# A change to a kernel

A Trainium2 kernel in raw Bass for eight cores. Each change is traced through the code before it is run; then its result is given, and at the end why.

## The inputs

From the reference program:

~~~python
kernel_name = 'mk_seq_preln_d1_jaxref_1024_432f44'
def setup_inputs(seed: int = 0):
    np.random.seed(seed)
    _w = jnp.asarray
    def _L0_attn_setup():
        import jax, jax.numpy as jnp
        import numpy as np
        B, T, D = (4, 4096, 1024)
        def _rmsnorm(y, w):
            return y * jax.lax.rsqrt(jnp.mean(y * y, axis=-1, keepdims=True) + 1e-06) * w
        key = jax.random.key(seed)
        ks = jax.random.split(key, 6)
        std = np.sqrt(2.0 / D).astype(np.float32)
        return {'x': jax.random.normal(ks[0], (B, T, D), dtype=jnp.float32), 'Wr': jax.random.normal(ks[1], (D, D), dtype=jnp.float32) * std, 'Wk': jax.random.normal(ks[2], (D, D), dtype=jnp.float32) * std, 'Wv': jax.random.normal(ks[3], (D, D), dtype=jnp.float32) * std, 'Wo': jax.random.normal(ks[4], (D, D), dtype=jnp.float32) * std, 'decay': jnp.ones((D,), dtype=jnp.float32) * 0.99, 'ln_w': jnp.ones((D,), dtype=jnp.float32)}
    _L0_attn_in = _L0_attn_setup()
    def _L0_ffn_setup():
        import jax, jax.numpy as jnp
        import numpy as np
        ALPHA = 1.0
        key = jax.random.key(seed)
        ks = jax.random.split(key, 7)
        B, S, IN, OUT = (8, 8192, 1024, 1024)
        RANK, DDIM, UDIM = (4, 100, 50)
        return {'hidden_states': jax.random.normal(ks[0], (B, S, IN), dtype=jnp.float32), 'W': jax.random.normal(ks[1], (OUT, IN), dtype=jnp.float32) * 0.02, 'b': jax.random.normal(ks[2], (OUT,), dtype=jnp.float32) * 0.02, 'lora_down': jax.random.normal(ks[3], (RANK, DDIM), dtype=jnp.float32) * 0.1, 'lora_up': jax.random.normal(ks[4], (UDIM, RANK), dtype=jnp.float32) * 0.1, 'down_aux': jax.random.normal(ks[5], (DDIM, IN), dtype=jnp.float32) * 0.03, 'up_aux': jax.random.normal(ks[6], (OUT, UDIM), dtype=jnp.float32) * 0.03}
    _L0_ffn_in = _L0_ffn_setup()
    _d = {
        "L0_attn_x": _L0_attn_in["x"],
        "L0_attn_Wr": _L0_attn_in["Wr"],
        "L0_attn_Wk": _L0_attn_in["Wk"],
        "L0_attn_Wv": _L0_attn_in["Wv"],
        "L0_attn_Wo": _L0_attn_in["Wo"],
        "L0_attn_decay": _L0_attn_in["decay"],
        "L0_attn_ln_w": _L0_attn_in["ln_w"],
        "L0_ffn_W": _L0_ffn_in["W"],
        "L0_ffn_b": _L0_ffn_in["b"],
        "L0_ffn_lora_down": _L0_ffn_in["lora_down"],
        "L0_ffn_lora_up": _L0_ffn_in["lora_up"],
        "L0_ffn_down_aux": _L0_ffn_in["down_aux"],
        "L0_ffn_up_aux": _L0_ffn_in["up_aux"],
    }
    _x0 = _d["L0_attn_x"]
    _d["L0_attn_x"] = jax.random.normal(jax.random.fold_in(jax.random.key(seed), 1), (4, 4096, 1024), dtype=_x0.dtype)
    del _x0
    return _d
~~~

## The kernel

This version passes the check below. Parts that the changes do not touch are left out, as marked.

~~~python
import numpy as np
import contextlib
import ml_dtypes
import concourse.bass as bass
import concourse.mybir as mybir
from concourse.bass_utils import run_bass_kernel_spmd
F32 = mybir.dt.float32
BF16 = mybir.dt.bfloat16
AF = mybir.ActivationFunctionType
ALU = mybir.AluOpType
B, T, D = 4, 4096, 1024
HALF = 2048
LN_CAP = 23.025850929940457
NP, NO, NG = 16, 32, 16
def build_nc():
# ... lines 16 to 18 left out
    x_own = dram("x_own", [HALF, D])
    x_pre = dram("x_pre", [HALF, D])
# ... lines 21 to 31 left out
    id_h = nc.dram_tensor("ident", [128, 128], BF16, kind="ExternalInput").ap()
    out_h = dram("out", [HALF, D], kind="ExternalOutput")
    with contextlib.ExitStack() as stk:
        def sb(name, shape, dtype):
            return stk.enter_context(nc.sbuf_tensor(name, shape, dtype))
        def sem(name):
            return stk.enter_context(nc.semaphore(name))
        WK = sb("WK", [128, 8192], BF16)
        WV = sb("WV", [128, 8192], BF16)
        WR = sb("WR", [128, 8192], BF16)
        WO = sb("WO", [128, 8192], BF16)
# ... lines 43 to 49 stand in the diff
        XR = [sb(f"XR{k}", [128, D], F32) for k in range(2)]
        ET = [sb(f"ET{k}", [128, 1024], F32) for k in range(2)]
        KP = sb("KP", [128, 1024], F32)
        STA = [sb(f"STA{k}", [128, 512], F32) for k in range(2)]
        TH = [sb(f"TH{k}", [128, 512], F32) for k in range(2)]
        iota = sb("iota", [128, 1024], F32)
# ... lines 56 to 61 stand in the diff
        lnd = sb("lnd", [128, 8], F32)
        nld = sb("nld", [128, 8], F32)
        cE = sb("cE", [128, 8], F32)
        tb = sb("tb", [128, 4], F32)
        bpre = sb("bpre", [128, 16], F32)
        bown = sb("bown", [128, 32], F32)
        acc = sb("acc", [128, 16], F32)
        carry = sb("carry", [128, 8], F32)
        kc_ = sb("kconst", [128, 4], F32)
        bn = sb("bn", [128, 4 * 12], F32)
# ... lines 72 to 80 left out
        PS = stk.enter_context(nc.psum_tensor("PS", [128, 8 * 512], F32))
        da = yT[0:100, 4096:5120]
        m1 = yT[0:4, 5120:6144]
        uaT = yT[0:50, 6144:7168]
        m2 = yT[0:50, 7168:8192]
        d_cst = sem("d_cst")
        d_x = [sem(f"d_x{k}") for k in range(8)]
        d_wk = [sem(f"d_wk{k}") for k in range(8)]
        d_wv = [sem(f"d_wv{k}") for k in range(8)]
        d_wr = [sem(f"d_wr{k}") for k in range(8)]
        d_wf = [sem(f"d_wf{k}") for k in range(2)]
        d_wo = [sem(f"d_wo{k}") for k in range(2)]
# ... lines 93 to 105 stand in the diff
        v_bn2, v_mv2, v_ve2 = sem("v_bn2"), sem("v_mv2"), sem("v_ve2")
        v_sq = sem("v_sq")
        v_uk, v_uv = sem("v_uk"), sem("v_uv")
        v_car = sem("v_car")
        v_st, v_cc, v_y = sem("v_st"), sem("v_cc"), sem("v_y")
        v_ss, v_x1, v_oa, v_out = sem("v_ss"), sem("v_x1"), sem("v_oa"), sem("v_out")
# ... lines 112 to 118 stand in the diff
        g_inv = sem("g_inv")
        block = stk.enter_context(nc.Block())
        def bank(k, n=1):
            return PS[:, k * 512:(k + n) * 512]
        def lnT_chunk(c):
            q, r = (c // 4) % 4, c % 4
# ... lines 125 to 131 stand in the diff
            return yT[:, o:o + 512]
        def y_chunk(g, m):
            o = ((g // 4) % 2) * 4096 + m * 512 + (g % 4) * 128
            return yT[:, o:o + 128]
        def x_tile(c):
            if c < 8:
                return (XT + X1 + XR)[c]
            return XT[(c - 8) % 3]
        def x_sem(c):
            if c < 8:
                return d_x[c], 16
            return d_x[(c - 8) % 3], 16 * ((c - 8) // 3 + 2)
# ... lines 144 to 156 stand in the diff
        def kp_own(i):
            return KP[:, (i % 2) * 512:(i % 2 + 1) * 512]
# ... lines 159 to 254 stand in the diff
                    ins = e.matmul(psum[:, h * 256:(h + 1) * 256],
                                   W[:, m * 1024 + kc * 128:m * 1024 + (kc + 1) * 128],
                                   lnT[:, o:o + 256], start=(kc == 0), stop=(kc == 7))
                return ins
            def proj(psum, W, m, q):
                for kc in range(8):
                    o = (q % 4) * 4096 + kc * 512
                    ins = e.matmul(psum, W[:, m * 1024 + kc * 128:
                                           m * 1024 + (kc + 1) * 128],
                                   lnT[:, o:o + 512], start=(kc == 0), stop=(kc == 7))
                return ins
            def k_bank(n):
# ... lines 267 to 295 stand in the diff
            proj(bank(3), WK, 1, 1).then_inc(p_k, 1)
            proj(bank(7), WV, 1, 1).then_inc(p_v, 1)
            for n in range(2, NP):
                blk, m = n // 8, n % 8
                if n < 8:
                    e.wait_ge(d_wk[m], 16)
                if n == 8:
                    block_ready(2)
                e.wait_ge(v_uk, n - 1)
                proj(bank(k_bank(n)), WK, m, 2 * blk)
                if n == 8:
                    for c in turns_of(n):
                        turn(c)
                    e.wait_ge(v_uv, n)
                    proj(bank(v_bank(n)), WV, m, 2 * blk)
                    block_ready(3)
                proj(bank(k_bank(n) + 1), WK, m, 2 * blk + 1).then_inc(p_k, 1)
                if n < 8:
                    e.wait_ge(d_wv[m], 16)
                if n != 8:
                    for c in turns_of(n):
                        turn(c)
                    e.wait_ge(v_uv, 1 if n == 2 else n)
                    proj(bank(v_bank(n)), WV, m, 2 * blk)
                proj(bank(v_bank(n) + 1), WV, m, 2 * blk + 1).then_inc(p_v, 1)
            def low_rank(k):
                pair = 2 if k % 2 == 0 else 4
                if k == 0:
                    e.wait_ge(v_uk, 16)
                    e.wait_ge(d_lora, 64)
                elif k == 1:
                    e.wait_ge(v_uv, 16)
                    e.wait_ge(v_m, 1)
                elif k == 2:
                    e.wait_ge(v_m, 2)
                else:
                    e.wait_ge(v_m, k - 1)
                for j in range(2):
                    cols = slice(j * 512, (j + 1) * 512)
                    if k == 0:
                        ins = e.matmul(bank(pair + j)[0:4, :], ldT[:], da[:, cols],
                                       start=True, stop=True)
                    elif k == 1:
                        ins = e.matmul(bank(pair + j)[0:50, :], luT[:], m1[:, cols],
                                       start=True, stop=True)
                    else:
                        kc = k - 2
                        ins = e.matmul(bank(pair + j),
                                       m2[:, kc * 128:(kc + 1) * 128],
                                       uaT[:, cols], start=True, stop=True)
# ... lines 346 to 356 stand in the diff
                if g == 0:
                    e.wait_ge(g_wo, 8)
                    e.wait_ge(v_m, 10)
                elif g == 13:
                    e.wait_ge(v_uv, 16 + NO)
                elif g >= 14:
                    e.wait_ge(v_x1, g - 1)
                else:
                    e.wait_ge(v_x1, g)
                o = o_bank(g)
                for m in range(8):
                    for j in range(2):
                        ins = e.matmul(bank(o + j), y_chunk(g, m),
                                       WO[:, m * 1024 + j * 512:
                                          m * 1024 + (j + 1) * 512],
# ... lines 372 to 402 stand in the diff
                if b == 0:
                    e.wait_ge(d_wr[m], 16)
                if i >= 1:
                    e.wait_ge(a_th, i)
                proj(bank(0), WR, m, 4 + b).then_inc(p_r, 1)
                if b == 0:
                    for k in ((0,), (1,), (2,), (3,), (4,), (5,), (6, 7), (8, 9))[m]:
# ... lines 410 to 430 stand in the diff
            def stats(c):
                s, n = x_sem(c)
                e.wait_ge(s, n)
                o = (c % 4) * 12
                x = x_tile(c)
                if c >= 4:
                    e.wait_ge(v_mv, c - 3)
                e.bn_stats(bn[:, o:o + 6], x[:, 0:512]).then_inc(v_bn, 1)
                e.bn_stats(bn[:, o + 6:o + 12], x[:, 512:1024]).then_inc(v_bn, 1)
                e.wait_ge(v_bn, 2 * c + 2)
                e.bn_aggr(mv[:, 2 * c:2 * c + 2], bn[:, o:o + 12]).then_inc(v_mv, 1)
                e.wait_ge(v_mv, c + 1)
                e.tensor_scalar_add(ve[:, c:c + 1], mv[:, 2 * c + 1:2 * c + 2], 1e-5
# ... lines 444 to 449 stand in the diff
            e.tensor_scalar_add(e8[:], e8[:], 1.0).then_inc(v_pro, 1)
            e.wait_ge(v_pro, 1)
            e.reciprocal(dec[:], e8[:]).then_inc(v_pro, 1)
            e.wait_ge(v_pro, 2)
            e.tensor_scalar_max(dec[:], dec[:], 1e-7).then_inc(v_pro, 1)
            for b in range(4):
                e.tensor_scalar_add(tb[:, b:b + 1], cst[:, 17:18], 512.0 * b
                                    ).then_inc(v_pro, 1)
            for c in range(5, 8):
                stats(c)
# ... lines 460 to 464 left out
            for b in range(4):
                e.tensor_scalar(bown[:, 8 * b:8 * b + 8], lnd[:], tb[:, b:b + 1],
                                LN_CAP, ALU.mult, ALU.add).then_inc(v_pro, 1)
            for n in range(NP):
# ... lines 469 to 475 left out
                e.scalar_tensor_tensor(KP[:], ET[n % 2][:], cE[:, m:m + 1],
                                       bank(2 * (n % 2), 2), ALU.min, ALU.mult
                                       ).then_inc(v_uk, 1)
                stats(8 + n)
                e.wait_ge(p_v, n + 1)
                e.wait_ge(v_uk, n + 1)
                e.scalar_tensor_tensor(KP[:], KP[:], 1.0, bank(6 if n == 1 else 4, 2),
                                       ALU.mult, ALU.mult,
# ... lines 484 to 487 left out
            e.tensor_scalar(carry[:], carry[:], cst[:, 16:17], None, ALU.mult
                            ).then_inc(v_car, 1)
            def low_rank(k):
                pair = 2 if k % 2 == 0 else 4
                e.wait_ge(p_m, k + 1)
                if k == 0:
                    e.tensor_copy(m1, bank(pair, 2)[0:4, :]).then_inc(v_m, 1)
                elif k == 1:
                    e.tensor_copy(m2, bank(pair, 2)[0:50, :]).then_inc(v_m, 1)
                else:
                    kc = k - 2
                    e.wait_ge(d_wf[kc % 2], 16 * (kc // 2 + 1))
                    e.tensor_tensor(WF[:, kc * 1024:(kc + 1) * 1024],
                                    wf_stage[kc % 2][:], bank(pair, 2), ALU.add
                                    ).then_inc(v_m, 1)
            def gate(i):
                b, m = i // 8, i % 8
                e.wait_ge(a_th, i + 1)
                e.wait_ge(v_st, i + 1)
                if b >= 2:
                    e.wait_ge(p_o, 4 * (b - 1))
                e.scalar_tensor_tensor(y_tile(b, m), TH[i % 2][:], 1.0,
                                       STA[i % 2][:], ALU.add, ALU.mult
                                       ).then_inc(v_y, 1)
                e.tensor_copy(carry[:, m:m + 1], STA[i % 2][:, 511:512]
                              ).then_inc(v_cc, 1)
            def sum_squares(g):
                e.wait_ge(p_s, g + 1)
# ... lines 516 to 522 stand in the diff
                e.tensor_scalar(sqe[:, g:g + 1], ssq[:, g:g + 1], 1.0 / 1024.0, 4e-6,
                                ALU.mult, ALU.add).then_inc(v_sq, 1)
# ... lines 525 to 536 stand in the diff
                e.bn_stats(bn[:, o:o + 6], x1[:, 0:512]).then_inc(v_bn2, 1)
                e.bn_stats(bn[:, o + 6:o + 12], x1[:, 512:1024]).then_inc(v_bn2, 1)
                e.wait_ge(v_bn2, 2 * g + 2)
                e.bn_aggr(mv[:, 64 + 2 * g:66 + 2 * g], bn[:, o:o + 12]
                          ).then_inc(v_mv2, 1)
                e.wait_ge(v_mv2, g + 1)
# ... lines 543 to 557 stand in the diff
                e.wait_ge(p_k, 16 + i + 1)
                e.wait_ge(a_e, 16 + i + 1)
                e.scalar_tensor_tensor(kp_own(i), e_own(i), 1.0, bank(6),
                                       ALU.min, ALU.mult).then_inc(v_uk, 1)
                if i > done:
                    gate(done)
                    done += 1
                e.wait_ge(p_v, 16 + i + 1)
                e.wait_ge(v_uk, 16 + i + 1)
                e.tensor_tensor(kp_own(i), kp_own(i), bank(7), ALU.mult
                                ).then_inc(v_uv, 1)
                e.wait_ge(v_uv, 16 + i + 1)
                if b == 0:
                    e.wait_ge(v_car, 2)
                else:
                    e.wait_ge(v_cc, i - 7)
                e.tensor_tensor_scan(out=STA[i % 2][:],
                                     data0=dec[:, m:m + 1].to_broadcast([128, 512]),
                                     data1=kp_own(i), initial=carry[:, m:m + 1],
                                     op0=ALU.mult, op1=ALU.add).then_inc(v_st, 1)
# ... lines 578 to 624 stand in the diff
                e.activation(out=lnc_of(c)[:], in_=x_tile(c)[:], func=AF.Identity,
                             bias=nb[:, c:c + 1], scale=rs[:, c:c + 1]
                             ).then_inc(a_ap, 1)
# ... lines 628 to 634 stand in the diff
            def decay_prefix(n):
                blk, m = n // 8, n % 8
                if n >= 2:
                    e.wait_ge(v_uk, n - 1)
                e.activation(out=ET[n % 2][:], in_=iota[:], func=AF.Exp,
                             scale=nld[:, m:m + 1],
                             bias=bpre[:, n:n + 1]).then_inc(a_e, 1)
            def decay_own(i):
                m = i % 8
                if i < 4:
                    e.wait_ge(v_uk, 15 + i // 2)
                else:
                    e.wait_ge(v_uk, 16 + i - 3)
                e.activation(out=e_own(i), in_=iota[:, 0:512], func=AF.Exp,
                             scale=lnd[:, m:m + 1],
                             bias=bown[:, i:i + 1]).then_inc(a_e, 1)
            def tanh(i):
                e.wait_ge(p_r, i + 1)
                if i >= 2:
                    e.wait_ge(v_y, i - 1)
                e.activation(out=TH[i % 2][:], in_=bank(0), func=AF.Tanh, scale=0.5
# ... lines 656 to 675 stand in the diff
                    e.activation(out=e8[:], in_=cst[:, 0:8], func=AF.Exp, scale=-1.0
                                 ).then_inc(a_pro, 1)
                if c == 5:
                    e.wait_ge(v_pro, 3)
                    e.activation(out=lnd[:], in_=dec[:], func=AF.Ln
                                 ).then_inc(a_pro, 1)
                    e.wait_ge(a_pro, 2)
                    e.activation(out=cE[:], in_=lnd[:], func=AF.Exp, scale=2047.0,
                                 bias=kc_[:, 0:1]).then_inc(a_pro, 1)
            evacuate(7)
            e.wait_ge(g_init, 1)
            e.wait_ge(v_pro, 10)
            decay_prefix(0)
            decay_prefix(1)
            for n in range(NP):
# ... lines 691 to 697 stand in the diff
                    for c in turns_of(n):
                        evacuate(c)
            e.wait_ge(v_pro, 14)
            decay_own(0)
# ... lines 702 to 723 stand in the diff
                if c == 0:
                    e.wait_ge(v_kc, 2)
                e.tensor_tensor(rs[:, c:c + 1], ve[:, c:c + 1], kc_[:, 2:3], ALU.pow
                                ).then_inc(g_rs, 1)
                e.wait_ge(g_rs, c + 1)
                e.tensor_scalar(nb[:, c:c + 1], mv[:, 2 * c:2 * c + 1],
                                rs[:, c:c + 1], -1.0, ALU.mult, ALU.mult
                                ).then_inc(g_nb, 1)
            def rsqrt_gate(g):
                e.wait_ge(v_sq, g + 1)
                e.tensor_tensor(inv[:, g:g + 1], sqe[:, g:g + 1], kc_[:, 2:3], ALU.pow
                                ).then_inc(g_inv, 1)
            def rsqrt_second(g):
                c = 32 + g
                e.wait_ge(v_ve2, g + 1)
                e.tensor_tensor(rs[:, c:c + 1], ve[:, c:c + 1], kc_[:, 2:3], ALU.pow
                                ).then_inc(g_rs2, 1)
                e.wait_ge(g_rs2, g + 1)
                e.tensor_scalar(nb[:, c:c + 1], mv[:, 2 * c:2 * c + 1],
                                rs[:, c:c + 1], -1.0, ALU.mult, ALU.mult
                                ).then_inc(g_nb2, 1)
# ... lines 745 to 750 stand in the diff
            weights(WK, Wk_h, 1, d_wk)
            rsqrt_first(1)
            weights(WV, Wv_h, 1, d_wv)
            rsqrt_first(2)
            e.iota(iota[:], pattern=[[1, 1024]], base=0, channel_multiplier=0,
                   allow_small_or_imprecise_dtypes=True).then_inc(g_init, 1)
            for m in range(2, 7):
                rsqrt_first(m + 1)
                weights(WK, Wk_h, m, d_wk)
                weights(WV, Wv_h, m, d_wv)
            weights(WK, Wk_h, 7, d_wk)
            weights(WV, Wv_h, 7, d_wv)
            def wf_load(kc):
                if kc >= 2:
                    e.wait_ge(v_m, 2 + kc - 1)
# ... lines 766 to 776 left out
            e.wait_ge(a_ap, 8)
            for c in range(8, 24):
                rsqrt_first(c)
                if 14 <= c < 22:
                    weights(WR, Wr_h, c - 14, d_wr)
                if 15 <= c < 23:
                    wo_load(c - 15)
                if c >= 16:
                    kc = c - 16
                    e.wait_ge(d_wo[kc % 2], 16 * (kc // 2 + 1))
                    if kc == 0:
                        e.wait_ge(d_cst, 16)
                    e.tensor_scalar(WO[:, kc * 1024:(kc + 1) * 1024],
                                    wo_stage[kc % 2][:], cst[:, 8 + kc:9 + kc], None,
                                    ALU.mult).then_inc(g_wo, 1)
            wf_load(0)
            wf_load(1)
            e.dma_start(out=bb[:], in_=b_h.broadcast_to((128, D))).then_inc(d_bb, 16)
            wf_load(2)
            rsqrt_first(24)
            wf_load(3)
            wf_load(4)
            rsqrt_first(25)
            wf_load(5)
            wf_load(6)
# ... lines 802 to 812 stand in the diff
        block.scalar(scalar_program)
        block.gpsimd(gpsimd_program)
    return nc
_nc_cache = None
def kernel(**inputs):
    global _nc_cache
    def arr(name):
        return np.ascontiguousarray(np.asarray(inputs[name], dtype=np.float32))
    def by_feature(w):
        return np.ascontiguousarray(
# ... lines 823 to 826 left out
    shared = {
# ... lines 828 to 837 left out
        "ident": np.eye(128, dtype=ml_dtypes.bfloat16),
# ... lines 839 to 841 left out
    if _nc_cache is None:
# ... lines 843 to 845 left out
    for cid in range(8):
# ... lines 847 to 852 left out
        in_maps.append(dict(
            shared, cst=cst,
            x_own=np.ascontiguousarray(x[b, h * HALF:(h + 1) * HALF]),
            x_pre=np.ascontiguousarray(x[b, 0:HALF])))
# ... lines 857 to 862 left out
~~~

## The check

Each version is built for the chip and then run in the instruction-level simulator with its race detector on. The run must end, and the outputs must be finite and agree with the reference within bounds. A version can fail by a data race, a semaphore race, a deadlock, NaN or inf, wrong values, a read of memory that it has not written, or a refusal by the build. The simulator fills memory that was never written with NaN and refuses most reads of bytes that still belong to an earlier tile.

## Change 1, to the kernel above

~~~diff
--- before.py
+++ after.py
@@ -43,7 +43,7 @@
         WF = sb("WF", [128, 8192], BF16)
         lnT = sb("lnT", [128, 4 * 8 * 512], BF16)
         yT = sb("yT", [128, 2 * 8 * 512], BF16)
-        ln2T = sb("ln2T", [128, 3 * 8 * 128], BF16)
+        ln2T = sb("ln2T", [128, 2 * 8 * 128], BF16)
         lnc = [sb(f"lnc{k}", [128, D], BF16) for k in range(4)]
         XT = [sb(f"XT{k}", [128, D], F32) for k in range(3)]
         X1 = [sb(f"X1_{k}", [128, D], F32) for k in range(3)]
@@ -56,6 +56,7 @@
         bb = sb("bb", [128, D], F32)
         ident = sb("ident_t", [128, 128], BF16)
         junk = sb("junk", [128, 128], F32)
+        warm = sb("warm", [128, 512], BF16)
         cst = sb("cst_t", [128, 24], F32)
         e8 = sb("e8", [128, 8], F32)
         dec = sb("dec", [128, 8], F32)
@@ -93,13 +94,11 @@
         d_lora = sem("d_lora")
         d_bb = sem("d_bb")
         d_id = sem("d_id")
-        d_T = [sem(f"d_T{k}") for k in range(4)]
-        d_T2 = [sem(f"d_T2_{k}") for k in range(3)]
-        d_xr = [sem(f"d_xr{k}") for k in range(2)]
-        d_st = [sem(f"d_st{k}") for k in range(3)]
+        d_xr = [sem(f"d_xr{k}") for k in range(4)]
+        d_st = [sem(f"d_st{k}") for k in range(5)]
         p_k, p_v, p_r = sem("p_k"), sem("p_v"), sem("p_r")
         p_s, p_o, p_f, p_m = sem("p_s"), sem("p_o"), sem("p_f"), sem("p_m")
-        p_t = sem("p_t")
+        p_t, p_t2 = sem("p_t"), sem("p_t2")
         v_pro = sem("v_pro")
         v_kc = sem("v_kc")
         v_bn, v_mv, v_ve = sem("v_bn"), sem("v_mv"), sem("v_ve")
@@ -112,7 +111,8 @@
         v_m = sem("v_m")
         a_pro = sem("a_pro")
         a_e, a_th = sem("a_e"), sem("a_th")
-        a_ap, a_ev, a_ap2 = sem("a_ap"), sem("a_ev"), sem("a_ap2")
+        a_ap, a_ev = sem("a_ap"), sem("a_ev")
+        a_ap2, a_ev2 = sem("a_ap2"), sem("a_ev2")
         g_init = sem("g_init")
         g_wo = sem("g_wo")
         g_rs, g_nb, g_rs2, g_nb2 = sem("g_rs"), sem("g_nb"), sem("g_rs2"), sem("g_nb2")
@@ -125,7 +125,7 @@
             v = lnT[:, q * 4096:(q + 1) * 4096].rearrange("p (k t) -> p k t", k=8)
             return v[:, :, r * 128:(r + 1) * 128]
         def ln2T_chunk(g):
-            s = g % 3
+            s = g % 2
             return ln2T[:, s * 1024:(s + 1) * 1024].rearrange("p (k t) -> p k t", k=8)
         def y_tile(b, m):
             o = (b % 2) * 4096 + m * 512
@@ -144,13 +144,15 @@
         def lnc_of(c):
             return lnc[c % 4] if c < 24 else lnc[c % 2]
         def turn_bank(c):
-            k = (1, 5, 3, 7)[c % 4] if c < 8 else 6 + c % 2
-            return PS[:, k * 512:(k + 1) * 512].bitcast(BF16)
+            k = (1, 5, 3, 7)[c % 4] if c < 8 else 6 + c % 2 if c < 23 else 1
+            return bank(k).bitcast(BF16)
         def turns_of(n):
             return {3: (8, 9), 4: (10,), 5: (11,), 6: (12,), 7: (13, 14), 8: (15,),
-                    9: (16,), 10: (17,), 11: (18,), 12: (19,)}.get(n, ())
-        def d_T_count(c):
-            return 16 * (c // 4 - 4)
+                    }.get(n, (7 + n,) if n > 8 else ())
+        def own_chunk(i):
+            if i == 0:
+                return 23
+            return 24 + i // 2 if i < 16 and i % 2 == 1 else None
         def e_own(i):
             s = i % 4
             return ET[s // 2][:, (s % 2) * 512:(s % 2 + 1) * 512]
@@ -159,96 +161,106 @@
         def o_bank(g):
             return 6 if g in (13, 15) else 2
         def f_bank(g):
-            return 0 if g == 14 else 4
+            return {13: 2, 15: 6}.get(g, 4)
+        def sq_place(g):
+            return bank(4 if g <= 12 else 0)[:, 0:128]
+        def x1_of(g):
+            return {14: XT[2], 15: KP}.get(g, X1[g % 3])
+        def xr_of(g):
+            return XT[g - 14] if g >= 14 else XR[g % 2]
+        def xr_sem(g):
+            return (d_xr[g - 12], 16) if g >= 14 else (d_xr[g % 2], 16 * (g // 2 + 1))
+        def st_sem(g):
+            return d_st[g - 11] if g >= 14 else d_st[g % 3]
         wf_stage = (X1[0], X1[1])
         wo_stage = (X1[2], XR[1])
         def sync_program(e):
-            def transpose_chunk(c):
-                e.wait_ge(a_ap, c + 1)
-                if c >= 24:
-                    e.wait_ge(d_T[c % 4], d_T_count(c - 4))
-                e.wait_ge(p_v, 8 if c < 24 else 16)
-                e.dma_start_transpose(lnT_chunk(c), lnc_of(c)[:]
-                                      ).then_inc(d_T[c % 4], 16)
-            def transpose_second(g):
-                e.wait_ge(a_ap2, g + 1)
-                if g >= 3:
-                    e.wait_ge(p_f, g - 2)
-                    e.wait_ge(d_T2[g % 3], 16 * (g // 3))
-                e.dma_start_transpose(ln2T_chunk(g), lnc[2 + g % 2][:]
-                                      ).then_inc(d_T2[g % 3], 16)
+            def x_load(c):
+                src = x_pre if c < 16 else x_own
+                r = c % 16
+                e.dma_start(out=x_tile(c)[:], in_=src[r * 128:(r + 1) * 128, :]
+                            ).then_inc(x_sem(c)[0], 16)
+            def x_next(c):
+                e.wait_ge(a_ap, c - 3 if c < 11 else c - 2)
+                x_load(c)
             def residual(g):
-                if g == 0:
-                    e.wait_ge(a_ap, 7)
-                elif g == 1:
+                if g == 1:
                     e.wait_ge(g_wo, 8)
-                else:
+                elif 2 <= g < 14:
                     e.wait_ge(v_x1, g - 1)
-                e.dma_start(out=XR[g % 2][:], in_=x_own[g * 128:(g + 1) * 128, :]
-                            ).then_inc(d_xr[g % 2], 16)
+                elif g >= 14:
+                    e.wait_ge(a_ap, 32)
+                e.dma_start(out=xr_of(g)[:], in_=x_own[g * 128:(g + 1) * 128, :]
+                            ).then_inc(xr_sem(g)[0], 16)
             def store(g):
                 e.wait_ge(v_out, g + 1)
-                e.dma_start(out=out_h[g * 128:(g + 1) * 128, :], in_=X1[g % 3][:]
-                            ).then_inc(d_st[g % 3], 16)
-            def x_load(c):
-                e.dma_start(out=x_tile(c)[:], in_=x_pre[c * 128:(c + 1) * 128, :]
-                            ).then_inc(x_sem(c)[0], 16)
+                e.dma_start(out=out_h[g * 128:(g + 1) * 128, :], in_=x1_of(g)[:]
+                            ).then_inc(st_sem(g), 16)
             e.dma_start(out=cst[:], in_=cst_h).then_inc(d_cst, 16)
             x_load(0)
             e.dma_start(out=ident[:], in_=id_h).then_inc(d_id, 16)
             x_load(2)
+            e.wait_ge(d_x[0], 16)
             x_load(4)
+            e.wait_ge(d_x[2], 16)
             x_load(6)
-            for c in range(8, 11):
-                e.wait_ge(a_ap, c - 3)
-                x_load(c)
-            for c in range(20, 24):
-                transpose_chunk(c)
+            for c in range(8, 28):
+                x_next(c)
             residual(0)
-            for k in range(4):
-                transpose_chunk(24 + k)
+            x_next(28)
             residual(1)
+            for c in range(29, 32):
+                x_next(c)
             for g in range(12):
-                if g < 4:
-                    transpose_chunk(28 + g)
                 residual(g + 2)
-                transpose_second(g)
                 if g >= 1:
                     store(g - 1)
-            transpose_second(12)
-            store(11)
-            residual(14)
-            transpose_second(13)
-            residual(15)
-            transpose_second(14)
-            store(12)
-            transpose_second(15)
-            store(13)
-            store(14)
-            store(15)
-            e.wait_ge(d_st[0], 16 * 6)
+                if g in (6, 7):
+                    residual(g + 8)
+            for g in range(11, 15):
+                store(g)
+            for j in range(2):
+                cols = slice(j * 512, (j + 1) * 512)
+                e.wait_ge(v_out, 16 + j)
+                e.dma_start(out=out_h[15 * 128:16 * 128, cols], in_=x1_of(15)[:, cols]
+                            ).then_inc(st_sem(15), 16)
+            e.wait_ge(d_st[0], 16 * 5)
             e.wait_ge(d_st[1], 16 * 5)
-            e.wait_ge(d_st[2], 16 * 5)
+            e.wait_ge(d_st[2], 16 * 4)
+            e.wait_ge(d_st[3], 16)
+            e.wait_ge(d_st[4], 32)
         def tensor_program(e):
             def block_ready(q):
-                if q < 5:
-                    e.wait_ge(a_ev, 4 * q + 4)
-                else:
-                    for r in range(4):
-                        e.wait_ge(d_T[r], d_T_count(4 * q + r))
+                e.wait_ge(a_ev, 4 * q + 4)
             def turn(c):
                 e.wait_ge(a_ap, c + 1)
                 if c == 0:
                     e.wait_ge(d_id, 16)
                 if 4 <= c < 8:
                     e.wait_ge(a_ev, c - 3)
-                elif c >= 8:
+                elif 8 <= c < 23:
                     e.wait_ge(v_uv, 2)
                     e.wait_ge(a_ev, c - 1)
+                elif c == 23:
+                    e.wait_ge(v_uk, 16)
+                else:
+                    e.wait_ge(a_ev, c)
+                    if c >= 29:
+                        e.wait_ge(a_ev2, c - 29)
                 for k in range(8):
                     ins = e.transpose(turn_bank(c)[:, k * 128:(k + 1) * 128],
                                       lnc_of(c)[:, k * 128:(k + 1) * 128], ident[:])
                 ins.then_inc(p_t, 1)
+            def turn_second(g):
+                e.wait_ge(a_ap2, g + 1)
+                e.wait_ge(a_ev, min(29 + g, 32))
+                if g >= 1:
+                    e.wait_ge(a_ev2, g)
+                src = lnc[2 + g % 2]
+                for k in range(8):
+                    ins = e.transpose(bank(1).bitcast(BF16)[:, k * 128:(k + 1) * 128],
+                                      src[:, k * 128:(k + 1) * 128], ident[:])
+                ins.then_inc(p_t2, 1)
             def proj_half(psum, W, m, q, h):
                 for kc in range(8):
                     o = (q % 4) * 4096 + kc * 512 + h * 256
@@ -267,29 +279,32 @@
                 return 2 * (n % 2)
             def v_bank(n):
                 return 6 if n == 1 else 4
+            e.wait_ge(v_kc, 3)
+            for _ in range(24):
+                e.matmul(bank(0), warm[:, 0:128], warm[:], start=True, stop=True)
             turn(0)
             turn(1)
+            turn(2)
             e.wait_ge(a_ev, 2)
             e.wait_ge(d_wk[0], 16)
             proj_half(bank(0), WK, 0, 0, 0)
             e.wait_ge(d_wv[0], 16)
             proj_half(bank(4), WV, 0, 0, 0)
-            turn(2)
             turn(3)
+            turn(4)
             e.wait_ge(a_ev, 4)
             proj_half(bank(0), WK, 0, 0, 1)
             proj_half(bank(4), WV, 0, 0, 1)
-            turn(4)
+            turn(5)
             e.wait_ge(d_wk[1], 16)
             proj(bank(2), WK, 1, 0)
-            turn(5)
+            turn(6)
             e.wait_ge(d_wv[1], 16)
             proj(bank(6), WV, 1, 0)
+            turn(7)
             e.wait_ge(a_ev, 6)
             proj_half(bank(1), WK, 0, 1, 0)
-            turn(6)
             proj_half(bank(5), WV, 0, 1, 0)
-            turn(7)
             e.wait_ge(a_ev, 8)
             proj_half(bank(1), WK, 0, 1, 1).then_inc(p_k, 1)
             proj_half(bank(5), WV, 0, 1, 1).then_inc(p_v, 1)
@@ -346,11 +361,15 @@
                 ins.then_inc(p_m, 1)
             def squares(g):
                 e.wait_ge(v_y, 8 * (g // 4) + 8)
-                if g >= 1:
+                if g == 0:
+                    e.wait_ge(v_m, 10)
+                elif 2 <= g <= 12:
+                    e.wait_ge(v_oa, g - 1)
+                elif g >= 13:
+                    e.wait_ge(a_th, NO)
                     e.wait_ge(v_ss, g)
-                out = bank(1)[:, (g % 4) * 128:(g % 4 + 1) * 128]
                 for m in range(8):
-                    ins = e.matmul(out, y_chunk(g, m), y_chunk(g, m),
+                    ins = e.matmul(sq_place(g), y_chunk(g, m), y_chunk(g, m),
                                    start=(m == 0), stop=(m == 7))
                 ins.then_inc(p_s, 1)
             def out_proj(g):
@@ -372,31 +391,40 @@
                                        start=(m == 0), stop=(m == 7))
                 ins.then_inc(p_o, 1)
             def ffn(g):
-                e.wait_ge(d_T2[g % 3], 16 * (g // 3 + 1))
-                if g == 14:
-                    e.wait_ge(a_th, NO)
-                    e.wait_ge(v_ss, 16)
-                elif g == 15:
-                    e.wait_ge(v_oa, 14)
+                e.wait_ge(a_ev2, g + 1)
+                if g in (13, 15):
+                    e.wait_ge(v_x1, g + 1 if g == 15 else 15)
+                elif g == 14:
+                    e.wait_ge(v_oa, 13)
                 elif g >= 1:
                     e.wait_ge(v_oa, g)
+                if g <= 11:
+                    e.wait_ge(v_ss, g + 2)
                 o = f_bank(g)
-                s = g % 3
-                for m in range(8):
+                def product(m, j):
+                    return e.matmul(bank(o + j), ln2T_chunk(g)[:, m, :],
+                                    WF[:, m * 1024 + j * 512:m * 1024 + (j + 1) * 512],
+                                    start=(m == 0), stop=(m == 7))
+                if g < 15:
+                    for m in range(8):
+                        product(m, 0)
+                        ins = product(m, 1)
+                    ins.then_inc(p_f, 1)
+                else:
                     for j in range(2):
-                        ins = e.matmul(bank(o + j),
-                                       ln2T[:, s * 1024 + m * 128:
-                                            s * 1024 + (m + 1) * 128],
-                                       WF[:, m * 1024 + j * 512:
-                                          m * 1024 + (j + 1) * 512],
-                                       start=(m == 0), stop=(m == 7))
-                ins.then_inc(p_f, 1)
+                        for m in range(8):
+                            ins = product(m, j)
+                        ins.then_inc(p_f, 1)
             for i in range(NO):
                 b, m = i // 8, i % 8
                 if m == 0:
                     block_ready(4 + b)
                 e.wait_ge(v_uk, 16 + i)
+                if i == 0:
+                    e.wait_ge(a_ev, 23)
                 proj(bank(6), WK, m, 4 + b).then_inc(p_k, 1)
+                if own_chunk(i) is not None:
+                    turn(own_chunk(i))
                 if i >= 1:
                     e.wait_ge(v_uv, 16 + i)
                 proj(bank(7), WV, m, 4 + b).then_inc(p_v, 1)
@@ -410,21 +438,28 @@
                         low_rank(k)
                 elif m % 2 == 1:
                     g = (b - 1) * 4 + m // 2
+                    if g >= 1:
+                        turn_second(g - 1)
                     squares(g)
                     out_proj(g)
                     if g >= 1:
                         ffn(g - 1)
             squares(12)
             out_proj(12)
-            ffn(11)
+            turn_second(11)
             squares(13)
             out_proj(13)
+            ffn(11)
             squares(14)
             out_proj(14)
-            ffn(12)
+            turn_second(12)
             squares(15)
             out_proj(15)
+            turn_second(13)
+            ffn(12)
+            turn_second(14)
             ffn(13)
+            turn_second(15)
             ffn(14)
             ffn(15)
         def vector_program(e):
@@ -444,6 +479,7 @@
                                     ).then_inc(v_ve, 1)
             e.memset(kc_[:, 0:1], LN_CAP).then_inc(v_kc, 1)
             e.memset(kc_[:, 2:3], -0.5).then_inc(v_kc, 1)
+            e.memset(warm[:], 0.0).then_inc(v_kc, 1)
             for c in range(5):
                 stats(c)
             e.wait_ge(a_pro, 1)
@@ -516,7 +552,7 @@
                 if g == 0:
                     e.wait_ge(d_id, 16)
                 e.scalar_tensor_tensor(
-                    junk[:], bank(1)[:, (g % 4) * 128:(g % 4 + 1) * 128], 1.0,
+                    junk[:], sq_place(g), 1.0,
                     ident[:], ALU.mult, ALU.mult,
                     accum_out=ssq[:, g:g + 1]).then_inc(v_ss, 1)
                 e.wait_ge(v_ss, g + 1)
@@ -525,12 +561,13 @@
             def residual(g):
                 e.wait_ge(p_o, g + 1)
                 e.wait_ge(g_inv, g + 1)
-                e.wait_ge(d_xr[g % 2], 16 * (g // 2 + 1))
-                if g >= 3:
+                s, n = xr_sem(g)
+                e.wait_ge(s, n)
+                if 3 <= g < 14:
                     e.wait_ge(d_st[g % 3], 16 * (g // 3))
-                x1 = X1[g % 3]
+                x1 = x1_of(g)
                 e.scalar_tensor_tensor(x1[:], bank(o_bank(g), 2), inv[:, g:g + 1],
-                                       XR[g % 2][:], ALU.mult, ALU.add
+                                       xr_of(g)[:], ALU.mult, ALU.add
                                        ).then_inc(v_x1, 1)
                 o = (g % 4) * 12
                 e.wait_ge(v_x1, g + 1)
@@ -543,15 +580,25 @@
                 e.tensor_scalar_add(ve[:, 32 + g:33 + g], mv[:, 65 + 2 * g:66 + 2 * g],
                                     1e-5).then_inc(v_ve2, 1)
             def finish(g):
-                x1 = X1[g % 3]
+                x1 = x1_of(g)
                 e.wait_ge(p_f, g + 1)
                 e.wait_ge(a_ap2, g + 1)
                 e.tensor_tensor(x1[:], x1[:], bank(f_bank(g), 2), ALU.add
                                 ).then_inc(v_oa, 1)
-                e.wait_ge(v_oa, g + 1)
+                e.wait_ge(v_oa, g + 1 if g < 14 else 16)
                 if g == 0:
                     e.wait_ge(d_bb, 16)
                 e.tensor_tensor(x1[:], x1[:], bb[:], ALU.add).then_inc(v_out, 1)
+            def finish_last():
+                x1 = x1_of(15)
+                e.wait_ge(a_ap2, 16)
+                e.tensor_tensor(x1[:], x1[:], bb[:], ALU.add).then_inc(v_oa, 1)
+                finish(14)
+                for j in range(2):
+                    cols = slice(j * 512, (j + 1) * 512)
+                    e.wait_ge(p_f, 16 + j)
+                    e.tensor_tensor(x1[:, cols], x1[:, cols], bank(f_bank(15) + j),
+                                    ALU.add).then_inc(v_out, 1)
             done = 0
             for i in range(NO):
                 b, m = i // 8, i % 8
@@ -578,47 +625,35 @@
                 if b == 0:
                     for k in ((0,), (1,), (2,), (3,), (4,), (5,), (6, 7), (8, 9))[m]:
                         low_rank(k)
-                    if m % 2 == 1:
-                        stats(24 + m // 2)
-                elif m % 2 == 1:
+                if b <= 1 and m % 2 == 0:
+                    stats(24 + i // 2)
+                if b >= 1 and m % 2 == 1:
                     g = (b - 1) * 4 + m // 2
                     sum_squares(g)
                     gate(done)
                     done += 1
-                    if b == 1:
-                        stats(28 + m // 2)
                     residual(g)
                     if g >= 1:
                         finish(g - 1)
             sum_squares(12)
             residual(12)
-            finish(11)
             sum_squares(13)
             residual(13)
+            finish(11)
             sum_squares(14)
             residual(14)
-            finish(12)
             sum_squares(15)
             residual(15)
+            finish(12)
             finish(13)
-            finish(14)
-            finish(15)
+            finish_last()
         def scalar_program(e):
             def x_load(c):
-                if c >= 11:
-                    e.wait_ge(a_ap, c - 2)
-                src = x_pre if c < 16 else x_own
-                r = c % 16
-                e.dma_start(out=x_tile(c)[:], in_=src[r * 128:(r + 1) * 128, :]
+                e.dma_start(out=x_tile(c)[:], in_=x_pre[c * 128:(c + 1) * 128, :]
                             ).then_inc(x_sem(c)[0], 16)
             def staging_free(c):
-                if c < 4:
-                    return
-                p = c - 4 if c < 26 else c - 2
-                if p < 20:
-                    e.wait_ge(p_t, p + 1)
-                else:
-                    e.wait_ge(d_T[p % 4], d_T_count(p))
+                if c >= 4:
+                    e.wait_ge(p_t, c - 3 if c < 26 else c - 1)
             def normalise(c):
                 e.wait_ge(g_nb, c + 1)
                 staging_free(c)
@@ -628,7 +663,7 @@
             def evacuate(c):
                 e.wait_ge(p_t, c + 1)
                 if c >= 16:
-                    e.wait_ge(p_v, 8)
+                    e.wait_ge(p_v, 8 if c < 24 else 16)
                 e.activation(out=lnT_chunk(c),
                              in_=turn_bank(c).rearrange("p (k t) -> p k t", k=8),
                              func=AF.Copy).then_inc(a_ev, 1)
@@ -656,20 +691,33 @@
                              ).then_inc(a_th, 1)
             def normalise_second(g):
                 e.wait_ge(g_nb2, g + 1)
-                if g >= 2:
-                    e.wait_ge(d_T2[(g - 2) % 3], 16 * ((g - 2) // 3 + 1))
+                if g < 2:
+                    e.wait_ge(p_t, 23 + g)
+                else:
+                    e.wait_ge(p_t2, g - 1)
                 k = 32 + g
-                e.activation(out=lnc[2 + g % 2][:], in_=X1[g % 3][:],
+                e.activation(out=lnc[2 + g % 2][:], in_=x1_of(g)[:],
                              func=AF.Identity, bias=nb[:, k:k + 1],
                              scale=rs[:, k:k + 1]).then_inc(a_ap2, 1)
-            for c in (1, 3, 5, 7):
-                x_load(c)
+            def evacuate_second(g):
+                e.wait_ge(p_t2, g + 1)
+                if g >= 2:
+                    e.wait_ge(p_f, g - 1)
+                e.activation(out=ln2T_chunk(g),
+                             in_=bank(1).bitcast(BF16).rearrange("p (k t) -> p k t", k=8),
+                             func=AF.Copy).then_inc(a_ev2, 1)
+            x_load(1)
+            x_load(3)
             e.wait_ge(v_kc, 1)
             e.activation(out=kc_[:, 1:2], in_=kc_[:, 0:1], func=AF.Exp
                          )
+            e.wait_ge(d_x[1], 16)
+            x_load(5)
             normalise(0)
             for c in range(1, 8):
                 normalise(c)
+                if c == 1:
+                    x_load(7)
                 evacuate(c - 1)
                 if c == 2:
                     e.wait_ge(d_cst, 16)
@@ -691,7 +739,6 @@
                 if n == 8:
                     evacuate(15)
                 normalise(8 + n)
-                x_load(11 + n)
                 if n + 2 < NP:
                     decay_prefix(n + 2)
                 if n != 8:
@@ -702,22 +749,27 @@
             decay_own(1)
             for i in range(NO):
                 b, m = i // 8, i % 8
+                if own_chunk(i) is not None:
+                    evacuate(own_chunk(i))
                 tanh(i)
+                if m % 2 == 1 and i >= 11:
+                    evacuate_second((b - 1) * 4 + m // 2 - 1)
+                if m % 2 == 0 and i >= 10:
+                    normalise_second((i - 10) // 2)
                 if i + 2 < NO:
                     decay_own(i + 2)
-                if b == 0 and m % 2 == 1:
-                    c = 24 + m // 2
-                    normalise(c)
-                    x_load(c + 3)
-                elif m % 2 == 1:
-                    g = (b - 1) * 4 + m // 2
-                    if b == 1:
-                        normalise(28 + g)
-                        if g == 0:
-                            x_load(31)
-                    normalise_second(g)
-            for g in range(12, 16):
-                normalise_second(g)
+                if b <= 1 and m % 2 == 0:
+                    normalise(24 + i // 2)
+            normalise_second(11)
+            evacuate_second(11)
+            normalise_second(12)
+            normalise_second(13)
+            evacuate_second(12)
+            evacuate_second(13)
+            normalise_second(14)
+            evacuate_second(14)
+            normalise_second(15)
+            evacuate_second(15)
         def gpsimd_program(e):
             def rsqrt_first(c):
                 e.wait_ge(v_ve, c + 1)
@@ -745,6 +797,7 @@
             def weights(dst, src, m, s):
                 e.dma_start(out=dst[:, m * 1024:(m + 1) * 1024], in_=src[m]
                             ).then_inc(s[m], 16)
+            e.wait_ge(d_x[0], 16)
             weights(WK, Wk_h, 0, d_wk)
             weights(WV, Wv_h, 0, d_wv)
             rsqrt_first(0)
@@ -802,11 +855,12 @@
             rsqrt_first(26)
             wf_load(7)
             rsqrt_first(27)
+            rsqrt_first(28)
             for g in range(16):
                 rsqrt_gate(g)
-                if g < 4:
-                    rsqrt_first(28 + g)
                 rsqrt_second(g)
+                if g < 3:
+                    rsqrt_first(29 + g)
         block.sync(sync_program)
         block.tensor(tensor_program)
         block.vector(vector_program)
~~~

### Trace

1. Hunks in order.
 - ln2T shrinks from 3 slots to 2. `warm` [128,512] BF16 is added.
 - d_T and d_T2 go. d_xr grows to 4 and d_st to 5. p_t2 and a_ev2 are new.
 - turn_bank is 6/7 for chunks 8..22 and bank 1 from 23. turns_of(n) gives (7+n) for n>8. own_chunk gives 23 at i=0 and 24+i//2 at odd i<16.
 - f_bank, sq_place, x1_of, xr_of, xr_sem and st_sem are new placements.
 - Sync: DMA transposes go, and all chunk loads from 8 up move here.
 - Tensor: 24 warm matmuls into bank 0, reordered first turns, turns inside the own loop, turn_second, new ffn waits.
 - Vector: memset of warm, stats(24+i//2) at even i, finish_last.
 - Scalar: loads removed, evacuate inside the own loop, normalise(24+i//2) at even i, evacuate_second.
 - GpSimd: wait on d_x[0], and rsqrt_first(28) plus a shifted 29..31.

2. Start-up. Do the warm matmuls read written bytes? `e.wait_ge(v_kc, 3)` covers the third increment, which is `e.memset(warm[:], 0.0)`. The later proj_half into bank 0 is on the same engine, and the Trainium skill's TensorE page says matmuls start and complete in program order. The memset needs nothing but the preceding vector code, so this closes.

3. New early waits. Sync waits d_x[0] and d_x[2] at 16, scalar waits d_x[1], gpsimd waits d_x[0]. Could a later increment of d_x[0] meet the gpsimd wait? x_next(8) waits a_ap 5, which needs g_nb 5, which gpsimd gives only after that wait. Ordered.

4. First turns. turn(4) reuses bank 1 and waits a_ev 1; turn(5) bank 5, a_ev 2; turn(6) bank 3, a_ev 3; turn(7) bank 7, a_ev 4. The halves into banks 1 and 5 wait a_ev 6, so chunks 4 and 5 are evacuated. Banks 3 and 7 are written after a_ev 8. Scalar evacuates c-1 right after normalise(c), so turn(7) gets a_ap 8 without needing a later PE instruction.

5. Prefix turns, n=9..15: turn(7+n), so 16..22. turn(16) at n=9 waits a_ap 17; normalise(16) is scalar's n=8 trip. turn(22) at n=15 waits a_ap 23, given by normalise(22) at n=14. evacuate(16) waits p_v 8, which frees lnT slot 0 from its n<8 readers. Loads: x_next(11) waits a_ap 9, and chunk 8 is the previous holder of XT[0]. These counts agree.

6. Own loop, i=0. Tensor: block_ready(4) is a_ev 20, then v_uk 16, a_ev 23 (evacuate(22) at n=15), proj K into bank 6, then turn(23). It waits a_ap 24 and v_uk 16; bank 1 was last read at n=14, so v_uk 16 covers it. normalise(23) needs g_nb 24, and gpsimd's loop `for c in range(8, 24)` reaches it. Scalar then does evacuate(23) with p_t 24 and p_v 8, tanh(0), decay_own(2), normalise(24). Everything up to tanh(0) and decay_own(2) can run.

7. When does normalise(24) get its input? It waits g_nb 25. The gpsimd order is unchanged here: `wf_load(0)`, `wf_load(1)`, the bb load, `wf_load(2)`, `rsqrt_first(24)`. The wf_load guard is `if kc >= 2: e.wait_ge(v_m, 2 + kc - 1)`, so wf_load(2) waits v_m 3. The rest of wf_load is left out, but this wait is printed.

8. Who gives v_m 3? v_m is incremented once per vector low_rank(k), and out_proj(0) asks for 10 after k=0..9. The third is low_rank(2). Vector runs it at i=2, from `((0,), (1,), (2,), ...)[m]`, after `e.wait_ge(p_m, k + 1)`, which is p_m 3. p_m 3 comes from tensor's low_rank(2), at tensor's i=2.

9. Can tensor reach i=2? At i=1, own_chunk(1) is 24 + 0 = 24, and `turn(own_chunk(i))` sits between proj K(1) and proj V(1). turn(24) begins with `e.wait_ge(a_ap, c + 1)`, which is a_ap 25, the increment of normalise(24). So:
 - tensor at turn(24), i=1, needs scalar normalise(24);
 - scalar needs g_nb 25 from gpsimd rsqrt_first(24);
 - gpsimd sits in wf_load(2), needing v_m 3;
 - vector low_rank(2) needs p_m 3;
 - tensor low_rank(2) is at i=2, behind turn(24).
 A closed cycle.

10. Could another increment open it? a_ap is incremented once per normalise, in order, so 24 is its value after chunk 23. g_nb is one per rsqrt_first: 24 after the c<24 loop. p_m is 2 at most before i=2, and tensor has not even issued low_rank(1), which follows turn(24) in the same trip; so p_m is 1 and v_m is 1. Nothing else is printed that adds to these.

11. A second edge closes independently. Scalar now runs normalise(24) in trip i=0, before tanh(1). Tensor's proj R(2) waits `a_th, i` = 2, which needs tanh(1). Even without turn(24), tensor would stop at i=2 before low_rank(2), and the same v_m 3 would be missing.

12. Was this order sound before? The old scalar trip issued normalise(24) at m=1 after tanh(1) and decay_own(3), and tensor had no turn inside the own loop; its block 6 readiness came only at i=16. Tensor could therefore reach low_rank(2) at i=2 with a_th 2, and v_m 3 released gpsimd. The change pulled normalise(24) one trip earlier and put a PE wait on it, while rsqrt_first(24) kept its place behind wf_load(2).

13. Remaining places, briefly. residual(14) and (15) load XT[0] and XT[1] after a_ap 32, and x1_of(14) = XT[2] is written after that DMA's d_xr[2]. The two half stores of chunk 15 total 32 on d_st[4], matching the final wait. ln2T with two slots is guarded by `p_f, g - 1` in evacuate_second. No new fault stands out there, and none of it is reached.

14. Weighing: the start-up and prefix accesses checked have a closing wait, so no race is foreseen before the own loop. The cycle in step 9 depends on no timing: program order and counts force it on every schedule. The forecast is that five queues run through the prefix, then tensor stops at turn(24), scalar at normalise(24), gpsimd in wf_load(2) and vector behind them, for ever.

Verdict before the run: it deadlocks (chance of passing: 3 in 100).

### Result

The version deadlocked.

~~~text
DeadlockException: Deadlock detected!
simulate(): machine quiescent with 5 timeline(s) still parked — deadlock:
  Core 0: ACT waits for PL, PL waits for DVE, DVE waits for PE, PE waits for ACT.
  Core 0: ACT is stuck at I-4314 (EventSemaphore, just before kernel.py:660): g_nb (Sem188) is 24 and must be >= 25. PL I-4775 (TensorScalarPtr, kernel.py:781) would add 1, but comes 5 instructions after I-4770, where PL is stuck; 7 more instructions would add to it.
  Core 0: PL is stuck at I-4770 (EventSemaphore, just before kernel.py:819): v_m (Sem177) is 1 and must be >= 3. DVE I-3309 (TensorCopy, kernel.py:532) would add 1, but comes 7 instructions after I-3302, where DVE is stuck; 8 more instructions would add to it.
  Core 0: DVE is stuck at I-3302 (EventSemaphore, just before kernel.py:614): p_v (Sem150) is 17 and must be >= 18. PE I-1108 (Matmult, kernel.py:274) would add 1, but comes 18 instructions after I-1090, where PE is stuck; 30 more instructions would add to it.
  Core 0: PE is stuck at I-1090 (EventSemaphore, just before kernel.py:251): a_ap (Sem181) is 24 and must be >= 25. ACT I-4316 (Activation, kernel.py:660) would add 1, but comes 2 instructions after I-4314, where ACT is stuck; 7 more instructions would add to it.
  Core 0: SP is stuck at I-92 (EventSemaphore, just before kernel.py:181): a_ap (Sem181) is 24 and must be >= 25. ACT I-4316 (Activation, kernel.py:660) would add 1, but comes 2 instructions after I-4314, where ACT is stuck; 7 more instructions would add to it.
~~~

## Trying a fix

Steps 7 to 9 found this cycle; the message has PE at `a_ap` 24 of 25, ACT at `g_nb` 24 of 25, PL at `v_m` 1 of 3, DVE at `p_v` 17 of 18. `rsqrt_first(24)`, and likewise 25 and 26, must precede `wf_load(2)`, (3) and (5). Separately, `turn_second(0)` follows `turn(29)` in bank 1, so needs `a_ev` 30.

~~~diff
--- before.py
+++ after.py
@@ -254,5 +254,5 @@
             def turn_second(g):
                 e.wait_ge(a_ap2, g + 1)
-                e.wait_ge(a_ev, min(29 + g, 32))
+                e.wait_ge(a_ev, min(30 + g, 32))
                 if g >= 1:
                     e.wait_ge(a_ev2, g)
@@ -846,12 +846,12 @@
             wf_load(1)
             e.dma_start(out=bb[:], in_=b_h.broadcast_to((128, D))).then_inc(d_bb, 16)
+            rsqrt_first(24)
             wf_load(2)
-            rsqrt_first(24)
+            rsqrt_first(25)
             wf_load(3)
             wf_load(4)
-            rsqrt_first(25)
+            rsqrt_first(26)
             wf_load(5)
             wf_load(6)
-            rsqrt_first(26)
             wf_load(7)
             rsqrt_first(27)
~~~

`stats(24)`, (25) and (26) run at vector trips 0, 2 and 4, and the loads before each rsqrt need no later turn, so the cycle opens. The stronger `a_ev` count is given by `evacuate(29 + g)` ahead of the same trip's `tanh`, which needs no `turn_second`; it adds no cycle. The tail's counts, recounted, close. What remains is a race in left-out lines or in the long own loop, none of which has run yet. Chance of passing: 85 in 100.

The patched version passed the check.

The run confirms both hunks together (not run on a chip); neither was tested alone. By the code, the second hunk opens the cycle: `wf_load(2)`, (3) and (5) now stand behind `rsqrt_first(24)`, (25) and (26). The first hunk orders `turn_second` behind the last evacuation of bank 1, which the cycle did not involve. Two phrases of the forecast are false. "needs no `turn_second`": `turn(30)` waits for `a_ev2` 1, from `turn_second(0)`; none needs the waiting one. "none of which has run yet": own trip 0 had run on PE and DVE, and on ACT up to `normalise(24)`.

## Why change 1 failed

The rule comes from the code: each queue runs in order, and a wait can be met only by an increment that does not stand behind it. Before the change the own loop had no turn, and `normalise(24)` came after `tanh(1)`, so `v_m` could reach 3.

The second rule: a quadrant of a PSUM bank may be rewritten only after its last reader. The old `d_T` and `d_T2` transposes used no bank. Count 29 covered the evacuations only up to `evacuate(28)`, while `turn(29)` had already filled bank 1 again.

A chip would hang too: engines have separate instruction streams and meet only through semaphores.

The trace in hindsight. Step 9 decided it. The message differs only in where DVE is held: at its i=1 wait for `p_v`, ahead of the `p_m` wait that the step names; PE gives both only after `turn(24)`. Step 10's value of 1 for `v_m` is confirmed. Step 11's second edge is sound but was not run alone.

Step 7 left the unseen rest of `wf_load` open; its printed wait was enough.

The trace did not examine `turn_second(0)`, and step 13 saw no new fault in the remaining places. The patched version raises the count there to 30; in the failing version the race was never reached.

To carry over. When a change moves a consumer (here `normalise`) to an earlier loop trip or adds a new one (here `turn`), check that its producer on another in-order queue does not stand behind a wait that can be met only by work queued behind that consumer, later in the same trip or in a later one.
